# A change to a kernel

A Trainium2 kernel in raw Bass. Each change is traced through the code before it is run; then its result is given, and at the end why.

## The inputs

The reference program's inputs, by name, type and shape:

~~~text
x: float32 [8, 512, 256]
ctx_1024: float32 [8, 512, 256]
mask_BxS2_ff0: float32 [8, 512]
mask_Bx1xS_if1: int32 [8, 1, 512]
g_xattn: float32 [2]
g_ffn: float32 [2]
L0_xattn_Wq: float32 [256, 256]
L0_xattn_bq: float32 [256]
L0_xattn_Wk: float32 [256, 256]
L0_xattn_bk: float32 [256]
L0_xattn_Wv: float32 [256, 256]
L0_xattn_bv: float32 [256]
L0_xattn_Wp: float32 [256, 256]
L0_xattn_bp: float32 [256]
L0_ffn_gate_weight: float32 [32, 256]
L0_ffn_gate_up_proj: float32 [32, 384, 256]
L0_ffn_down_proj: float32 [32, 256, 192]
L1_xattn_Wq: float32 [256, 256]
L1_xattn_bq: float32 [256]
L1_xattn_Wk: float32 [256, 256]
L1_xattn_bk: float32 [256]
L1_xattn_Wv: float32 [256, 256]
L1_xattn_bv: float32 [256]
L1_xattn_Wo: float32 [256, 256]
L1_xattn_bo: float32 [256]
L1_ffn_wg: float32 [256, 8]
L1_ffn_w1: float32 [8, 256, 1024]
L1_ffn_b1: float32 [8, 1024]
L1_ffn_w2: float32 [8, 1024, 256]
L1_ffn_b2: float32 [8, 256]
~~~

## The kernel

This version passes the check below. Parts that the changes do not touch are left out, as marked.

~~~python
from contextlib import ExitStack
import concourse.bass as bass
from concourse import mybir
from concourse.alu_op_type import AluOpType as ALU
F32 = mybir.dt.float32
BF16 = mybir.dt.bfloat16
U32 = mybir.dt.uint32
I32 = mybir.dt.int32
ACT = mybir.ActivationFunctionType
AX = mybir.AxisListType
P = 128
B, S, D = 8, 512, 256
T = B * S
# ... lines 14 to 35 left out
def sb(c, ctx, name, shape, dt=F32):
    return ctx.enter_context(c.nc.sbuf_tensor(name, shape, dt))
class Semaphores:
# ... lines 39 to 45 left out
    def __exit__(self, *_):
# ... lines 47 to 58 left out
def pipeline(eng, n_items, prologue, iteration):
    prologue((0, 0))
    iteration((0, 0), (0, 1))
    with eng.Fori(1, n_items // 2) as it:
        iteration((it - 1, 1), (it, 0))
        iteration((it, 0), (it, 1))
    iteration((n_items // 2 - 1, 1), None)
def constants(c, g_xattn, g_ffn, table, rows1, x1, x3):
    nc, ctx = c.nc, c.ctx
    c.ident = sb(c, ctx, "ident", [P, P])
    c.identb = sb(c, ctx, "identb", [P, P], BF16)
    c.before = sb(c, ctx, "before", [P, P], BF16)
    c.onesb = sb(c, ctx, "onesb", [P, P], BF16)
# ... lines 72 to 100 left out
def constants_vector(c, dve, ii, empty):
    dve.memset(c.onesb[:, :], 1.0)
# ... lines 103 to 121 left out
def constants_gpsimd(c, pool, ii):
    pool.memset(c.ident[:, :], 0.0)
    pool.memset(c.identb[:, :], 0.0)
# ... lines 125 to 145 left out
    for m in (c.ident, c.identb):
# ... lines 147 to 157 left out
N_MX, N_ST = 2, 3
TRIPS = {
# ... lines 160 to 166 left out
    43: ("v", 2, 1, 0, 1), 45: ("lg", -1, 0, 0, 0), 47: ("v", 2, 1, 1, 1), 51: ("q", 3, 0, 0, 1), 52: ("rank", -1, 0, 0, 0),
    53: ("q", 3, 0, 1, 1), 55: ("o", 0, 2, 0, 0), 56: ("q", 3, 1, 0, 1), 60: ("q", 3, 1, 1, 1)}
PER_ITEM = {"x": 2, "q": 2, "c": 2, "k": 2, "v": 2, "o": 4, "n": 2, "p": 2, "y": 2, "lg": 1, "rank": 1, "shift": 2, "list": 1}
TWO_PARTS = ("q", "k", "v", "p")
BANK = {(kind, t): bank for kind, _, t, _, bank in TRIPS.values()}
# ... lines 172 to 202 left out
class Layer:
    def __init__(self, c, ctx, layer):
        t_ = lambda name, shape, dt=F32: sb(c, ctx, f"{name}_{layer}", shape, dt)
        sem = lambda n: ctx.enter_context(c.nc.semaphore(f"{n}_{layer}"))
# ... lines 207 to 214 left out
        if layer:
            self.mask3 = t_("mask3", [P, B * S], BF16)
            self.maskc = t_("maskc", [P, B * NT])
# ... lines 218 to 244 left out
def attention(c, layer, a, x_in, ctx_in, mask, wq, bq, wk, bk, wv, bv, wp, bp, wroute, x_out, rows,
# ... lines 246 to 248 left out
    E = E0 if layer == 0 else E1
# ... lines 250 to 260 left out
    MAX_BANKS = shared_banks() if causal else whole_banks()
    N_MAX = len(MAX_BANKS)
# ... lines 263 to 271 left out
    with ExitStack() as ctx:
        t_ = lambda name, shape, dt=F32: sb(c, ctx, f"{name}_{layer}", shape, dt)
        phase_sems = ctx.enter_context(Semaphores(nc))
        sem = lambda n: phase_sems(f"{n}_{layer}")
# ... lines 276 to 322 left out
        bank_ = lambda n: ctx.enter_context(nc.psum_tensor(f"{n}_{layer}", [P, 512], F32))
        work = [bank_(f"work{i}") for i in range(N_BANK)]
        mxb = [bank_(f"mxb{i}") for i in range(N_MX)]
        stb = [bank_(f"stb{i}") for i in range(N_ST)]
        ob = bank_("ob")
        if layer == 0:
            route_nat, bv3 = pt[0:E0, 0, 0:D], pt[:, 0, D:D + 3 * NC].rearrange("p (c r) -> p c r", c=NC)
            mrow = pt[0:B, 1, :]
            mparts = pt[0:B, 2:4, :].rearrange("p n s -> p (n s)").bitcast(BF16)[:, 0:3 * S].rearrange("p (r s) -> p r s", r=3)
# ... lines 332 to 335 left out
        names = ("x_in", "c_in", "res_in", "parts_out", "x_out", "scat0", "scat1", "shift_in0", "shift_in1",
                 "max_full", "max_free", "st_full", "st_free", "pt_free", "ob_evac",
# ... lines 338 to 344 left out
        stack_in = [[sem(f"stack_in{i}_{g}") for g in range(GROUPS)] for i in range(2)]
        N_STACK = 16 * (13 if causal else 12)
        block = ctx.enter_context(nc.Block(no_gpsimd_drain=True))
        ITERATIONS = range(-2, B + 2)
        FRONT = ("x", "q", "c", "k", "v")
        def item(it, k):
            return it + k if 0 <= it + k < B else None
        def bank_of(kind, t, b=None):
# ... lines 353 to 358 left out
        def max_bank(n, u):
            i = MAX_NO[u]
            if n == 0 and i < EARLY:
                ring = (*mxb, *stb)
                return ring[i % len(ring)], i - len(ring) + 1
            return mxb[i % N_MX], N_MAX * n + i - N_MX + 1
# ... lines 365 to 382 left out
        def _(sp):
# ... lines 384 to 449 left out
            if layer == 0:
                sp.wait_ge(a.m_rdy, 6)
                sp.dma_start(mask_dram.rearrange("r b s -> b r s"), mparts).then_inc(a.m_out, 16)
                sp.wait_ge(s["blank_rdy"], 1)
                sp.dma_start(slots.rearrange("(p h) o -> p (h o)", p=P), stored[:, :]).then_inc(s["blank_out"], 16)
            first_store()
            if layer == 0:
                sp.wait_ge(a.m_out, 16)
                sp.wait_ge(a.w_ones, 32)
            for g in range(GROUPS):
                stack(0, g)
                if g == 0:
                    load_x(2)
            if layer == 0:
                sp.dma_start(kst[1][ROW_SHIFT:ROW_SHIFT + 3, :, :], ones).then_inc(a.w_ones1, 16)
                sp.dma_start(qst[1][ROW_MASK:ROW_MASK + 3, :, :], ones).then_inc(a.w_ones1, 16)
                empty_store(c, sp, empty)
            load_residual(0)
            for it in ITERATIONS:
                prev, cur, nxt, nn, n3 = (item(it, k) for k in range(-1, 4))
                nn = nn or None
                if nxt:
                    stack(nxt, 3)
                if nn is not None and nn + 1 < B:
                    load_ctx(nn + 1)
                if cur is not None:
                    shift(cur, 1)
                if n3 is not None and 2 < n3 + 1 < B:
                    load_x(n3 + 1)
                if nn is not None:
                    parts_store(nn)
                    stack(nn, 0)
                if nxt == 0:
                    shift(nxt, 0)
                if prev is not None:
                    store(prev)
                if nn is not None:
                    stack(nn, 1)
                if prev is not None and cur is not None:
                    load_residual(cur)
                if nxt:
                    shift(nxt, 0)
                if nn is not None:
                    stack(nn, 2)
                if ffn and cur == B - 1:
                    sp.wait_ge(s["st_full"], N_SCORE * (B - 1))
                    for src, dst in zip(ffn, (a.w1, a.w2, a.b1, a.b2)):
                        sp.dma_start(dst, src, allow_slow_non_contiguous=True).then_inc(s["ffn_in"], 16)
                if layer == 0 and prev is not None:
                    store_rows(prev)
                if layer == 0 and cur == 0:
                    sp.wait_ge(c.empty_out, 16)
                if layer == 0 and cur is not None:
                    for dst in c.spares[cur::B]:
                        sp.dma_start(dst, c.blank[0:dst.shape[0], 0:dst.shape[1]]).then_inc(c.empty0, 16)
            if ffn:
                sp.wait_ge(s["ffn_in"], 64)
            if layer == 0:
                for par in range(2):
                    sp.wait_ge(s[f"scat{par}"], 16 * NSCAT * (LISTED // 2))
                sp.dma_start(stored[:, :], slots.rearrange("(p h) o -> p (h o)", p=P)).then_inc(s["stored_in"], 16)
                sp.wait_ge(s["stored_in"], 16)
            sp.wait_ge(s["x_out"], 16 * B)
            if layer == 0:
                sp.wait_ge(c.empty_out, 16)
                sp.wait_ge(a.w_ones1, 32)
                sp.wait_ge(s["row_out"], 16 * B)
                sp.wait_ge(c.empty0, 16 * len(c.spares))
# ... lines 518 to 523 stand in the diff
                bank = t if kind in ("q", "v") and b == 0 else BANK[kind, t]
                if held[bank]:
                    before, value = held[bank]
                    pe.wait_ge(evac[before], value)
                held[bank] = (kind, PER_ITEM[kind] * (b - LISTED if kind == "list" else b) + t + 1)
            def trip(kind, b, t, part):
                out = bank_of(kind, t, b)
                if part == 0:
                    bank_free(kind, b, t)
                if kind == "x" or kind == "c":
                    if t == 0:
                        if kind == "x":
                            pe.wait_ge(s["xn_rdy"], b + 1)
                        else:
                            pe.wait_ge(s["c_in"], 16 * (b + 1))
                    src = xn if kind == "x" else crow
                    for i in range(NT):
                        done = pe.transpose(out[:, i * P:(i + 1) * P], src[:, i, t * P:(t + 1) * P], c.ident[:, :])
                elif kind == "q":
                    if t == 0 and part == 0:
                        pe.wait_ge(evac["x"], 2 * b + 2)
                        if layer == 0 and b == 0:
                            pe.wait_ge(a.w_in, 32)
                    done = pe.matmul(out[:, :], wq_s[:, part, t * P:(t + 1) * P], xT[:, part, :],
                                     start=part == 0, stop=part == 1 and not layer)
                    if layer and part == 1:
                        done = pe.matmul(out[:, :], bq3[:, t * P:(t + 1) * P], mask3[:, b * S:(b + 1) * S], start=False, stop=True)
                elif kind == "k":
                    if t == 0 and part == 0:
                        pe.wait_ge(evac["c"], 2 * b + 2)
                        if layer == 0 and b == 0:
                            pe.wait_ge(a.b_in, 48)
                    done = pe.matmul(out[:, :], wk_s[:, part, t * P:(t + 1) * P], cT[:, part, :], start=part == 0, stop=part == 1)
                elif kind == "v":
                    tt = 2 * t + part
                    for ci in range(NC):
                        done = pe.matmul(out[:, part * D:(part + 1) * D], cT[:, ci, tt * P:(tt + 1) * P], wv_s[:, ci, :],
                                         start=ci == 0, stop=ci == NC - 1)
                elif kind == "o":
                    pe.wait_ge(s["ob_evac"], 4 * b + t + 1)
                    for i in range(NT):
                        done = pe.transpose(out[:, i * P:(i + 1) * P], oT[t % 2][:, i * P:(i + 1) * P], c.ident[:, :])
                elif kind == "n":
                    if t == 0:
                        pe.wait_ge(evac["o"], 4 * b + 4)
                    for i in range(NT):
                        done = pe.transpose(out[:, i * P:(i + 1) * P], on[:, i, t * P:(t + 1) * P], c.ident[:, :])
                elif kind == "p":
                    if t == 0 and part == 0:
                        pe.wait_ge(evac["n"], 2 * b + 2)
                    tt = 2 * t + part
                    for ci in range(NC):
                        pe.matmul(out[:, part * D:(part + 1) * D], onT[:, ci, tt * P:(tt + 1) * P], wp_s[:, ci, :],
                                  start=ci == 0, stop=False)
                    done = pe.matmul(out[:, part * D:(part + 1) * D], c.onesb[:, :], bp3[:, :], start=False, stop=True)
                elif kind == "y":
                    if t == 0:
                        pe.wait_ge(s["row_rdy"], b + 1)
                    for i in range(NT):
                        done = pe.transpose(out[:, i * P:(i + 1) * P], rowb[b % N_ROW][:, i, t * P:(t + 1) * P], c.ident[:, :])
                elif kind == "lg":
                    pe.wait_ge(evac["y"], 2 * b + 2)
                    for i in range(NT):
                        for ci in range(NC):
                            done = pe.matmul(out[:, i * E:(i + 1) * E], yT[:, ci, i * P:(i + 1) * P], wr_s[:, ci, :],
                                             start=ci == 0, stop=ci == NC - 1)
                elif kind == "rank":
                    pe.wait_ge(s["sel_rdy"], b + 1)
                    for k in range(NSEL):
                        for i in range(NT + 1):
# ... lines 594 to 596 left out
                            for ii in range(i):
                                done = pe.matmul(out[:, o:o + E], c.onesb[:, :], sel[:, k, ii, :],
                                                 start=i == NT and ii == 0, stop=ii == i - 1)
                elif kind == "list":
                    pe.wait_ge(s["lo_rdy"], 4 * (b - LISTED) + part + 1)
                    for k in range(8):
                        done = pe.matmul(out[:, N_HI * part:N_HI * (part + 1)], lo1[part % 2][:, k, :], hv[part % 2][:, k, :],
                                         start=k == 0, stop=k == 7)
                else:
                    pe.wait_ge(s["mrdy"], 2 * b + t + 1)
                    for qt in range(NT):
                        done = pe.matmul(out[0:3 * HALF, qt * P:(qt + 1) * P],
                                         m3[t][:, qt, :, :].rearrange("p r h -> p (r h)"), c.identb[:, :], start=True, stop=True)
                if part == 1 or kind not in TWO_PARTS:
                    done.then_inc(full[kind], 1)
            def maxima(n, u):
                par = n % 2
                rows_used = STACK + 3 if causal else STACK
                if u % 16 == 0:
                    pe.wait_ge(stack_in[par][u // 16], N_STACK * (n // 2 + 1))
                    if n == 0 and u == 0:
                        pe.wait_ge(a.w_ones, 32)
                        if causal:
                            pe.wait_ge(a.w_put, 1)
                    if causal and n == 1 and u == 0:
                        pe.wait_ge(a.w_ones1, 32)
                if u not in MAX_BANKS:
                    return
                bank, freed = max_bank(n, u)
                wait(pe, s["max_free"], freed)
                for h, qt, at in MAX_BANKS[u]:
                    out, nk = bank[:, at:at + k_to(qt)], k_to(qt)
                    last = pe.matmul(out, qst[par][0:rows_used, h, qt * P:(qt + 1) * P], kst[par][0:rows_used, h, 0:nk],
                                     start=True, stop=not causal)
                    if causal:
                        last = pe.matmul(out[:, nk - P:nk], c.identb[:, :], c.hide_max[:, :], start=False, stop=True)
                last.then_inc(s["max_full"], 1)
            def scores(b, u):
                par = b % 2
                if u % 32 == 0:
                    pe.wait_ge(s[f"shift_in{u // 32}"], 48 * (b + 1))
                if u not in SCORE_BANKS:
                    return
                no = N_SCORE * b + SCORE_NO[u]
                if no == 0:
                    pe.wait_ge(s["max_free"], EARLY)
                wait(pe, s["st_free"], no - N_ST + 1)
                bank = stb[no % N_ST]
                for h, kt, at in SCORE_BANKS[u]:
                    to = at if PACKED else q_from(kt)
                    last = pe.matmul(bank[:, to:to + S - q_from(kt)], kst[par][0:ROWS, h, kt * P:(kt + 1) * P],
                                     qst[par][0:ROWS, h, q_from(kt):S], start=True, stop=not causal)
                    if causal:
                        last = pe.matmul(bank[:, to:to + P], c.identb[:, :], c.hide_st[:, :], start=False, stop=True)
                last.then_inc(s["st_full"], 1)
            def values(b, g, call):
                at = sorted(VALUE_CALLS)[call]
                if g == 0 and call == 0:
                    pe.wait_ge(evac["v"], 2 * b + 2)
                scored = sum(u < 16 * (g + 1) and u // 16 == g and {kt for _, kt, _ in SCORE_BANKS[u]} <= USED[at] for u in SCORE_BANKS)
                pe.wait_ge(s["st_free"], N_SCORE * b + N_SCORE // GROUPS * g + scored)
                if call == 0:
                    wait(pe, s["ob_evac"], 4 * b + g)
                for kt in VALUE_CALLS[at]:
                    for j in range(4):
                        last = pe.matmul(ob[32 * j:32 * j + 32, q_from(kt):S], va[b % 3][:, kt, 4 * g + j, :],
                                         weights_of(b, g, kt, j), start=kt == 0, stop=kt == VALUE_CALLS[max(VALUE_CALLS)][-1],
                                         tile_position=(0, 32 * j))
# ... lines 665 to 673 stand in the diff
                    last = pe.transpose(stb[0][:, cc * E0:(cc + 1) * E0], route_nat[:, cc * P:(cc + 1) * P], c.ident[0:E0, 0:E0])
                last.then_inc(a.w_t, 1)
                pe.wait_ge(a.bv_rdy, 2)
                for ci in range(NC):
                    last = pe.matmul(ob[0:3, 0:D], bv3[:, ci, :], wp_s[:, ci, :], start=ci == 0, stop=ci == NC - 1)
                last.then_inc(a.bv_out, 1)
            if layer == 0:
                pe.wait_ge(c.tables, 2)
            first()
            if layer == 0:
                set_up()
            for it in ITERATIONS:
                prev, cur, nxt = (item(it, k) for k in range(-1, 2))
                if it == 0:
                    pe.wait_ge(a.va_ones, 1)
                    if layer == 0:
                        pe.wait_ge(c.made, 1)
                        pe.wait_ge(a.b_chain, N_SPLIT + 2)
                for u in range(STEPS):
                    if cur is not None:
                        scores(cur, u)
                    if u < BEHIND and cur is not None:
                        maxima(cur, u + STEPS - BEHIND)
                    if u >= BEHIND and nxt is not None:
                        maxima(nxt, u - BEHIND)
                    for call, at in enumerate(sorted(VALUE_CALLS)):
                        if u == at - 16 and prev is not None:
                            values(prev, GROUPS - 1, call)
                        if u >= at and (u - at) % 16 == 0 and cur is not None:
# ... lines 703 to 708 stand in the diff
        def _(act):
            def exps(b, u):
                if u not in SCORE_BANKS:
                    return
                no = N_SCORE * b + SCORE_NO[u]
                if PACKED and u % 16 in (0, 7):
                    wait(act, s["pt_free"], N_CALL * b + u // 16 * 2 - (1 if u % 16 == 0 else 0))
                if not PACKED and u % 4 == 0:
                    last = quad(b, u) - PT_SLOTS // 4
                    wait(act, s["pt_free"], last // (4 // len(VALUE_CALLS)) + 1)
                act.wait_ge(s["st_full"], no + 1)
                q0 = 0 if PACKED else q_from(SCORE_BANKS[u][0][1])
                act.activation(pt[:, slot(b, u), q0:S], stb[no % N_ST][:, q0:S], ACT.Exp, scale=SCALE).then_inc(s["st_free"], 1)
            def outputs(b, g):
                act.wait_ge(s["pt_free"], N_CALL * b + len(VALUE_CALLS) * (g + 1))
                wait(act, full["o"], 4 * b + g - 1)
                act.activation(oT[g % 2][:, :], ob[:, :], ACT.Copy).then_inc(s["ob_evac"], 1)
            def evacuate(kind, b, t):
                src = bank_of(kind, t, b)
                act.wait_ge(full[kind], 2 * b + t + 1)
                if kind == "x":
                    wait(act, full["q"], 2 * b)
                    act.activation(xT[:, t, :], src[:, :], ACT.Copy).then_inc(evac["x"], 1)
                elif kind == "c":
                    wait(act, full["v"], 2 * b)
                    act.activation(cT[:, t, :], src[:, :], ACT.Copy).then_inc(evac["c"], 1)
                elif kind == "n":
                    wait(act, full["p"], 2 * b)
                    act.activation(onT[:, t, :], src[:, :], ACT.Copy).then_inc(evac["n"], 1)
                elif kind == "y":
                    wait(act, full["lg"], b)
                    act.activation(yT[:, t, :], src[:, :], ACT.Copy).then_inc(evac["y"], 1)
                elif kind == "v":
                    if t == 0 and b == 0:
                        act.wait_ge(a.va_ones, 1)
                    if layer == 0 and t == 0 and 0 < b < 3:
                        act.wait_ge(a.va_ones, b + 1)
                    if t == 0 and b > 2:
                        act.wait_ge(s["pt_free"], N_CALL * (b - 2))
                    act.activation(va[b % 3][:, 2 * t:2 * t + 2, :, 0:DH],
                                   src[:, :].rearrange("p (t h d) -> p t h d", t=2, h=HEADS), ACT.Copy).then_inc(evac["v"], 1)
                else:
                    side = 0 if kind == "q" else 1
                    if t == 0:
                        wait(act, s["parts_out"], 16 * b)
                        if b == 1:
                            act.wait_ge(s["k_out"], 16)
                    if layer and side == 0:
                        hi = act.activation(parts[:, 0, 0, t, :], src[:, :], ACT.Copy)
                        done = act.activation(qk[:, 0, t, :], src[:, :], ACT.Copy)
                    else:
                        bias = (bq_s, bk_s)[side][:, t:t + 1]
                        hi = act.activation(parts[:, side, 0, t, :], src[:, :], ACT.Identity, bias=bias)
                        done = act.activation(qk[:, side, t, :], src[:, :], ACT.Identity, bias=bias)
                    if t == 1:
                        hi.then_inc(s["hi_" + kind], 1)
                    done.then_inc(evac[kind], 1)
            def norm1_apply(n, i):
                if i == 0:
                    act.wait_ge(s["rstd_rdy"], n + 1)
                    wait(act, full["x"], 2 * n)
                last = act.activation(xn[:, i, :], xin[:, i, :], ACT.Identity, bias=shift1[:, i:i + 1], scale=rstd[:, i:i + 1])
                if i == NT - 1:
                    last.then_inc(s["xn_rdy"], 1)
            def norm2_apply(b, i):
                if i == 0:
                    act.wait_ge(s["rstd2_rdy"], b + 1)
# ... lines 776 to 817 left out
            for it in ITERATIONS:
                prev, cur, nxt, nn, n3 = (item(it, k) for k in range(-1, 4))
                nn = nn or None
                if layer == 0 and it == 0:
# ... lines 822 to 824 left out
                for u in range(STEPS):
# ... lines 826 to 845 left out
                    if u in TRIPS:
                        kind, k, t, part, _ = TRIPS[u]
                        ours = kind in ("x", "c", "n", "y") or kind in ("q", "k", "v") and part == 1
                        if ours and item(it, k) is not None and (kind not in FRONT or item(it, k) > 0):
                            evacuate(kind, item(it, k), t)
        @block.vector
        def _(dve):
# ... lines 853 to 863 left out
            def maxima(n, u):
                got, _ = max_bank(n, u)
                dve.wait_ge(s["max_full"], N_MAX * n + MAX_NO[u] + 1)
                (h, qt, _), *others = MAX_BANKS[u]
# ... lines 868 to 873 left out
                last.then_inc(s["max_free"], 1)
            def shift_part(n, hf, r):
                heads = slice(HALF * hf, HALF * hf + HALF)
                link, at = s[f"mchain{hf}"], 4 * n + 2 * r
                if r == 0:
                    dve.wait_ge(s["max_free"], N_MAX * n + N_MAX // 2 * (hf + 1))
# ... lines 880 to 915 left out
            def route(b, link):
                lg = bank_of("lg", 0)[:, 0:NT * E].rearrange("p (t e) -> p t e", t=NT)
# ... lines 918 to 920 left out
                if link == 0:
                    dve.wait_ge(full["lg"], b + 1)
                    last = dve.tensor_reduce(lmx[:, :], lg, AX.X, ALU.max)
                elif link == 1:
                    dve.tensor_tensor(lgs[:, :, :], lg, bc(lmx[:, :]), ALU.subtract).then_inc(s["lg_rdy"], 1)
                    dve.wait_ge(s["lg_rdy"], b + 1)
                    dve.sem_inc(evac["lg"], 1)
# ... lines 928 to 1087 left out
            for it in ITERATIONS:
                done, prev, cur, nxt, nn, n3 = (item(it, k) for k in range(-2, 4))
                for u in range(STEPS):
                    if layer == 0 and it == -2 and u == 14:
# ... lines 1092 to 1138 left out
            if token is not None:
                dve.wait_ge(s["lchain"], B - LISTED)
                dve.scalar_tensor_tensor(out=part_[:, :, :], in0=listed[:, :, :], scalar=0.0, in1=c.tile_no[:, :].rearrange("p (t h) -> p t h", t=NT),
                                         op0=ALU.is_gt, op1=ALU.mult).then_inc(s["lchain"], 1)
                dve.wait_ge(s["lchain"], B - LISTED + 1)
                dve.tensor_tensor(listed[:, :, :], listed[:, :, :], part_[:, :, :], ALU.add).then_inc(s["lchain"], 1)
                dve.wait_ge(s["lchain"], B - LISTED + 2)
                dve.tensor_reduce(found[:, :], listed[:, :, :].rearrange("p t h -> p h t"), AX.X, ALU.add).then_inc(s["lchain"], 1)
                dve.wait_ge(s["lchain"], B - LISTED + 3)
                dve.wait_ge(s["stored_in"], 16)
                dve.tensor_tensor(found[:, :], found[:, :], stored[:, :], ALU.add).then_inc(s["lchain"], 1)
                dve.wait_ge(s["lchain"], B - LISTED + 4)
                dve.scalar_tensor_tensor(out=missing[:, :], in0=found[:, :], scalar=0.0, in1=c.spare1[:, :],
                                         op0=ALU.is_equal, op1=ALU.mult).then_inc(s["lchain"], 1)
                dve.wait_ge(s["lchain"], B - LISTED + 5)
                dve.scalar_tensor_tensor(out=token[:, :], in0=found[:, :], scalar=-1.0, in1=missing[:, :],
                                         op0=ALU.add, op1=ALU.add).then_inc(s["lchain"], 1)
            if tot0 is not None:
                dve.wait_ge(evac["rank"], B)
# ... lines 1158 to 1167 left out
        def _(pool):
# ... lines 1169 to 1218 left out
            for it in ITERATIONS:
                done, prev, nn, n3 = item(it, -2), item(it, -1), item(it, 2), item(it, 3)
                nn = nn or None
                for u in range(STEPS):
                    if layer == 0 and it == -2 and u == 15:
# ... lines 1224 to 1242 left out
            if layer:
                for par in range(2):
                    pool.wait_ge(s[f"scat{par}"], 16 * NSCAT * (B // 2))
def experts0(c, table, gate_up, down, x, token, a, mask, wq, bq, wk, bk, wv, bv, wp, bp, wroute):
# ... lines 1247 to 1251 left out
    with ExitStack() as ctx:
# ... lines 1253 to 1270 left out
        bank = [ctx.enter_context(nc.psum_tensor(f"e0_bank{i}", [P, 512], F32)) for i in range(7)]
        x_b, gu_b, dn_b, g_b, u_b, y_b = bank[0], bank[1:3], bank[3], bank[4], bank[5], bank[6]
# ... lines 1273 to 1278 left out
        mcol_i, mcol = t_("mcol_i", [B * NT, P], I32), t_("mcol", [B * NT, P])
        block = ctx.enter_context(nc.Block(no_gpsimd_drain=True))
        @block.sync
        def _(sp):
# ... lines 1283 to 1293 left out
                    for b_, s_ in ((bp, b_f[0]), (bq, b_f[1])):
                        sp.dma_start(s_[:, :], b_.partition_broadcast(3)).then_inc(a.b_in, 16)
                    sp.dma_start(mrow_i, mask.partition_broadcast(3)).then_inc(a.b_in, 16)
                    sp.dma_start(mcol_i[:, :], mask.rearrange("(n p) -> n p", p=P)).then_inc(a.b_in, 16)
                    sp.dma_start(a.wr[:, :, :], wroute.rearrange("(c p) e -> p c e", p=P)).then_inc(a.b_in, 16)
                if e == 2:
                    sp.wait_ge(a.stack_ones, 1)
                    for i in range(2):
                        sp.dma_start(a.kst[i][STACK:STACK + 3, :, :], a.m3T[0][0:3, :].unsqueeze(1).to_broadcast([3, HEADS, S])).then_inc(a.w_ones, 16)
            sp.wait_ge(a.w_ones, 32)
        @block.tensor
        def _(pe):
            def set_up(e):
                m = e - 4
                wait(pe, a.w_put, m)
                if m < 4:
                    pe.wait_ge(a.w_in, 64)
                    for co in range(NC):
                        for ci in range(NC):
                            last = pe.transpose(put_b[:, ci * D + co * P:ci * D + (co + 1) * P], nat[m][:, co, ci * P:(ci + 1) * P], c.ident[:, :])
                    last.then_inc(a.w_t, 1)
                elif m == 4:
                    pe.wait_ge(a.m_t, 2)
                    pe.transpose(put_b[:, 0:B * NT], mcol[:, :], c.ident[0:B * NT, 0:B * NT]).then_inc(a.w_t, 1)
                else:
                    pe.wait_ge(a.bv_rdy, 1)
                    for ci in range(NC):
                        last = pe.matmul(put_b[0:3, 0:D], bv3[:, ci, :], a.wp[:, ci, :], start=ci == 0, stop=ci == NC - 1)
                    last.then_inc(a.bv_out, 1)
            def turn(e):
                par = e % 2
                pe.wait_ge(rows_in[e % N_ROW], 16 * TILES * (e // N_ROW + 1))
                wait(pe, s["x_evac"], e)
                for cc in range(NC):
                    for i in range(TILES):
                        last = pe.transpose(x_b[:, cc * CAP0 + i * P:cc * CAP0 + (i + 1) * P],
                                            row[e % N_ROW][:, i, cc * P:(cc + 1) * P], c.ident[:, :])
                last.then_inc(s["x_full"], 1)
                pe.wait_ge(weights_in[par], 80 * (e // 2 + 1))
                for cc in range(NC):
                    wait(pe, s[("gu0_evac", "gu1_evac")[cc]], e)
                    for q in range(3):
                        last = pe.transpose(gu_b[cc][:, q * P:(q + 1) * P], gu_nat[par][:, q, cc * P:(cc + 1) * P], c.ident[:, :])
                    last.then_inc(s["gu_full"], 1)
                wait(pe, s["dn_evac"], e)
                for f, n_f in ((0, P), (1, FR)):
                    for cc in range(NC):
                        last = pe.transpose(dn_b[0:n_f, f * D + cc * P:f * D + (cc + 1) * P],
                                            dn_nat[par][:, cc, f * P:f * P + n_f], c.ident[:, :])
                last.then_inc(s["dn_full"], 1)
            def up(e):
                par = e % 2
                pe.wait_ge(s["x_evac"], e + 1)
                pe.wait_ge(s["gu0_evac"], e + 1)
                pe.wait_ge(s["gu1_evac"], e + 1)
                wait(pe, s["h_done"], e)
                for q, out in ((0, g_b[:, 0:CAP0]), (2, g_b[:, CAP0:2 * CAP0]), (1, u_b[:, 0:CAP0])):
                    for ci in range(NC):
                        last = pe.matmul(out, guT[par][:, ci, q, :], xT[par][:, ci, :], start=ci == 0, stop=ci == NC - 1)
                    if q > 0:
                        last.then_inc(s["up_full"], 1)
            def down_(e):
                pe.wait_ge(s["h_done"], e + 1)
                pe.wait_ge(s["dn_evac"], e + 1)
                wait(pe, s["y_done"], e)
                for i in range(TILES):
                    for f in range(2):
# ... lines 1361 to 1366 stand in the diff
                if e + 1 < E0:
                    turn(e + 1)
                if e > 0:
                    down_(e - 1)
                if 4 <= e < 10:
                    set_up(e)
            down_(E0 - 1)
        @block.scalar
        def _(act):
            def evac(e):
                act.wait_ge(s["gu_full"], 2 * e + 1)
                wait(act, s["up_full"], 2 * (e - 1))
                act.activation(guT[e % 2][:, 0, :, :].rearrange("p q f -> p (q f)"), gu_b[0][:, 0:3 * P], ACT.Copy).then_inc(s["gu0_evac"], 1)
                act.wait_ge(s["dn_full"], e + 1)
                wait(act, s["y_full"], e - 2)
                act.activation(dnT[e % 3][:, 0, :], dn_b[:, 0:D], ACT.Copy)
                act.activation(dnT[e % 3][0:FR, 1, :], dn_b[0:FR, D:2 * D], ACT.Copy).then_inc(s["dn_evac"], 1)
            evac(0)
            for e in range(E0):
                act.wait_ge(s["up_full"], 2 * e + 1)
                act.activation(sg[:, 0, :], g_b[:, 0:CAP0], ACT.Silu)
                act.activation(sg[0:FR, 1, :], g_b[FR:P, CAP0:2 * CAP0], ACT.Silu).then_inc(s["silu_done"], 1)
                if e + 1 < E0:
                    evac(e + 1)
        @block.vector
        def _(dve):
            def evac(e):
                dve.wait_ge(s["x_full"], e + 1)
                wait(dve, s["up_full"], 2 * (e - 1))
                dve.tensor_copy(xT[e % 2][:, :, :].rearrange("p c s -> p (c s)"), x_b[:, :]).then_inc(s["x_evac"], 1)
                dve.wait_ge(s["gu_full"], 2 * e + 2)
                dve.tensor_copy(guT[e % 2][:, 1, :, :].rearrange("p q f -> p (q f)"), gu_b[1][:, 0:3 * P]).then_inc(s["gu1_evac"], 1)
            def hidden(e):
                dve.wait_ge(s["silu_done"], e + 1)
                dve.wait_ge(s["up_full"], 2 * e + 2)
                wait(dve, s["y_full"], e - 1)
                dve.tensor_tensor(h[e % 2][:, 0, :], u_b[:, 0:CAP0], sg[:, 0, :], ALU.mult)
                dve.tensor_tensor(h[e % 2][0:FR, 1, :], g_b[0:FR, CAP0:2 * CAP0], sg[0:FR, 1, :], ALU.mult).then_inc(s["h_done"], 1)
            def result(e):
                dve.wait_ge(s["y_full"], e + 1)
                wait(dve, added[(e - 3) % 2], 16 * TILES * ((e - 3) // 2 + 1))
                for i in range(TILES):
                    last = dve.tensor_scalar(y[e % 3][:, i, :], y_b[:, i * D:(i + 1) * D], row[e % N_ROW][:, i, D + e:D + e + 1],
                                             c.gates[:, 2:3], ALU.mult, ALU.mult)
                last.then_inc(s["y_done"], 1)
            def set_up(e):
                if e == 0:
                    dve.memset(a.m3T[0][:, :], 1.0).then_inc(a.stack_ones, 1)
                elif e < 4:
                    dve.memset(a.va[e - 1][:, :, :, :], 1.0)
                    if e == 1:
                        dve.memset(a.bq3[:, :], 0.0)
                        dve.memset(a.bp3[:, :], 0.0)
                    if e == 2:
                        dve.memset(a.mask3[:, :], 0.0).then_inc(a.zeroed, 1)
                    if e == 3:
                        dve.sem_inc(a.va_ones, 1)
                        dve.wait_ge(a.b_in, 112)
                        dve.tensor_copy(bv3[:, :, :], a.bv[:, :].unsqueeze(2).to_broadcast([P, NC, 3]))
                        dve.tensor_scalar(mcol[:, :], mcol_i[:, :], 0.0, None, ALU.not_equal).then_inc(a.m_t, 1)
                        dve.wait_ge(a.zeroed, 1)
                        dve.tensor_scalar(a.mask3[0:3, :], mrow_i, 0.0, None, ALU.not_equal).then_inc(a.m_t, 1)
                elif e < 7:
                    dve.wait_ge(a.w_t, e - 3)
                    dve.tensor_copy((a.wq, a.wk, a.wv)[e - 4][:, :, :], put_b[:, :].rearrange("p (c n) -> p c n", c=NC)).then_inc(a.w_put, 1)
                elif e == 7:
                    dve.wait_ge(a.w_t, 4)
                    dve.tensor_scalar(a.wp[:, :, :], put_b[:, :].rearrange("p (c n) -> p c n", c=NC), c.gates[:, 1:2], None, ALU.mult).then_inc(a.w_put, 1)
                elif e == 8:
                    dve.wait_ge(a.w_t, 5)
                    dve.tensor_copy(a.maskc[:, :], put_b[:, 0:B * NT]).then_inc(a.w_put, 1)
# ... lines 1438 to 1465 left out
        def _(pool):
# ... lines 1467 to 1488 left out
def experts1(c, a, rows, w1, w2, x, out):
# ... lines 1490 to 1492 left out
    with ExitStack() as ctx:
# ... lines 1494 to 1503 left out
        w1_s, w2_s = [a.w1, t_("w1", [P, NC, F1])], [a.w2, t_("w2", [P, HC, D])]
        xT = two("xT", [P, NC, CAP1])
        h = a.h
        y = two("y", [P, TILES, D])
        sums = t_("sums", [P, TILES, D])
        b1_e = two("b1_e", [P, HC])
        b1_s, b2_s, gidx = a.b1, a.b2, a.gidx
        gidx_e = two("gidx_e", [P, TILES], U32)
        wcol, token = two("wcol", [P, TILES]), two("token", [P, TILES], U32)
        hb = [ctx.enter_context(nc.psum_tensor(f"e1_h_bank{i}", [P, 512], F32)) for i in range(4)]
        yb = [ctx.enter_context(nc.psum_tensor(f"e1_y_bank{i}", [P, 512], F32)) for i in range(2)]
        xb = ctx.enter_context(nc.psum_tensor("e1_x_bank", [P, 512], F32))
        at = lambda per, b, extra=0: count(per, b[0], b[1], extra)
        block = ctx.enter_context(nc.Block())
        @block.sync
        def _(sp):
            def first(n):
                pass
            def load(n):
                par = n[1]
                e = n[0] * 2 + n[1]
                wait_apart(sp, s["y_full"], at(4, n, -4), s["passed"])
                sp.dma_start(w1_s[par][:, :, :], w1[bass.ds(e, 1)].rearrange("o (c p) f -> p (o c) f", p=P)).then_inc(weights_in[par], 16)
                sp.dma_start(w2_s[par][:, :, :], w2[bass.ds(e, 1)].rearrange("o (c p) d -> p (o c) d", p=P)).then_inc(weights_in[par], 16)
            def iteration(cur, nxt):
                if nxt:
                    load(nxt)
            pipeline(sp, E1, first, iteration)
            sp.wait_ge(s["added"], 16 * TILES * (E1 - 1))
            sp.dma_start(out, x[0:T, :]).then_inc(s["copied"], 16)
            sp.wait_ge(s["copied"], 16)
            sp.wait_ge(s["written"], 16 * TILES)
        @block.tensor
        def _(pe):
            def turn(n, k):
                par, cc, hf = n[1], k % 2, k // 2
                if cc == 0:
                    pe.wait_ge(rows_in[par][hf], n[0] * HALF_IN + HALF_IN)
                wait(pe, s["x_evac"], at(4, n, k))
                for i in range(4):
                    last = pe.transpose(xb[:, i * P:(i + 1) * P], row[par][:, 4 * hf + i, cc * P:(cc + 1) * P], c.ident[:, :])
                last.then_inc(s["x_full"], 1)
            def up(b, blk, k0, k1):
                par = b[1]
                if k0 == 0 and blk == 0:
                    wait(pe, weights_in[par], b[0] * 32 + 32 * par)
                if k0 == 0:
                    pe.wait_ge(s["x_evac"], at(4, b, 2 * blk + 2))
                for k in range(k0, k1):
                    q = 8 * blk + k
                    wait(pe, s[("act_h", "dve_h")[q % 2]], at(8, b, q // 2 - 1))
                    for ci in range(NC):
                        last = pe.matmul(hb[q % 4][:, :], w1_s[par][:, ci, k * P:(k + 1) * P],
                                         xT[par][:, ci, blk * HALF:(blk + 1) * HALF], start=ci == 0, stop=ci == NC - 1)
                    last.then_inc(s["h_full"], 1)
            def down(b, blk, nxt=None):
                par = b[1]
                pe.wait_ge(s["act_h"], at(8, b, 4 * blk + 4))
                pe.wait_ge(s["dve_h"], at(8, b, 4 * blk + 4))
                for t in range(2):
                    trip = 2 * blk + t
                    wait(pe, s["y_evac"], at(4, b, trip - 1))
                    for i in range(2):
                        for k in range(HC):
                            last = pe.matmul(yb[t][:, i * D:(i + 1) * D], h[blk][:, k, (2 * t + i) * P:(2 * t + i + 1) * P],
                                             w2_s[par][:, k, :], start=k == 0, stop=k == HC - 1)
                        if i == 1:
                            last.then_inc(s["y_full"], 1)
# ... lines 1572 to 1577 stand in the diff
                for k in range(2, 4):
                    turn(n, k)
            def iteration(cur, nxt):
                up(cur, 1, 0, HC)
                down(cur, 0, nxt)
                if nxt:
                    up(nxt, 0, 0, HC)
                down(cur, 1)
            pipeline(pe, E1, prologue, iteration)
        @block.scalar
        def _(act):
            def evac(n, k):
                par, cc, hf = n[1], k % 2, k // 2
                act.wait_ge(s["x_full"], at(4, n, k + 1))
                act.activation(xT[par][:, cc, hf * HALF:(hf + 1) * HALF], xb[:, :], ACT.Copy).then_inc(s["x_evac"], 1)
            def hidden(b, blk, ks):
                par = b[1]
                if blk == 0:
                    act.wait_ge(s["small"], at(1, b, 1))
                for k in ks:
                    q = 8 * blk + k
                    act.wait_ge(s["h_full"], at(16, b, q + 1))
                    act.activation(h[blk][:, k, :], hb[q % 4][:, :], ACT.Relu, bias=b1_e[par][:, k:k + 1]).then_inc(s["act_h"], 1)
            def prologue(n):
                for k in range(2):
                    evac(n, k)
                hidden(n, 0, (0, 2, 4, 6))
                for k in range(2, 4):
                    evac(n, k)
            def iteration(cur, nxt):
                hidden(cur, 1, (0, 2, 4, 6))
                if nxt:
                    for k in range(4):
                        evac(nxt, k)
                    hidden(nxt, 0, (0, 2, 4, 6))
            pipeline(act, E1, prologue, iteration)
        @block.vector
        def _(dve):
            def pick(n):
                par = n[1]
                e = n[0] * 2 + n[1]
                for half in rows_in[par]:
                    wait(dve, half, n[0] * HALF_IN)
                wait(dve, s["act_h"], at(8, n, -8))
                dve.tensor_copy(gidx_e[par][:, :].unsqueeze(1), gidx[:, bass.ds(e, 1), :]).then_inc(s["picked"], 1)
                dve.tensor_copy(b1_e[par][:, :].unsqueeze(1), b1_s[:, bass.ds(e, 1), :]).then_inc(s["small"], 1)
            def gates(n):
                par = n[1]
                e = n[0] * 2 + n[1]
                for half in rows_in[par]:
                    dve.wait_ge(half, n[0] * HALF_IN + HALF_IN)
                wait(dve, s["added"], at(16 * TILES, n, -16 * TILES))
                dve.tensor_copy(token[par][:, :], row[par][:, :, D])
                dve.tensor_scalar(wcol[par][:, :].unsqueeze(2), row[par][:, :, bass.ds(e + (D + 1), 1)],
                                  c.gates[:, 3:4], None, ALU.mult).then_inc(s["picked"], 1)
            def hidden(b, blk, ks):
                par = b[1]
                if blk == 0:
                    dve.wait_ge(s["small"], at(1, b, 1))
                for k in ks:
                    q = 8 * blk + k
                    dve.wait_ge(s["h_full"], at(16, b, q + 1))
                    dve.tensor_scalar(h[blk][:, k, :], hb[q % 4][:, :], b1_e[par][:, k:k + 1], 0.0, ALU.add, ALU.max).then_inc(s["dve_h"], 1)
            def result(b, blk, last=False):
                par = b[1]
                e = b[0] * 2 + b[1]
                if blk == 0:
# ... lines 1645 to 1675 left out
        def _(pool):
# ... lines 1677 to 1712 left out
def program(nc, a, out):
    with ExitStack() as ctx:
# ... lines 1715 to 1722 left out
        mask_dram = dram("mask_parts", (3, B, S), BF16)
# ... lines 1724 to 1743 left out
def kernel(**inputs):
# ... lines 1745 to 1753 left out
    out = nc.dram_tensor("out_x", (B, S, D), F32, kind="ExternalOutput").ap()
# ... lines 1755 to 1757 left out
~~~

## The check

Each version is built for the chip and then run in the instruction-level simulator with its race detector on. The run must end, and the outputs must be finite and agree with the reference within bounds. A version can fail by a data race, a semaphore race, a deadlock, NaN or inf, wrong values, a read of memory that it has not written, or a refusal by the build. The simulator fills memory that was never written with NaN and refuses most reads of bytes that still belong to an earlier tile. The race detector takes semaphore waits and drains, with what follows from them, as order. Queue order serves between TensorE's matmuls and transposes, except in the row-tile case below; on another engine it does not order a compute instruction's write after an earlier compute instruction's read, whatever the distance. It also counts as data races, when nothing orders them, two engines on one PSUM bank and 32-partition quadrant, reads included; two matmuls from different row tiles of one tiling mode into one bank and quadrant; and two Pool instructions in which different Q7 cores both read or both write the same 16 partitions, the cores being counted from each operand's start partition. A wait on an engine's compute instruction covers its earlier compute instructions. Most reads of SBUF or PSUM bytes last written under another tensor's name are refused, padding included.

## Change 1, to the kernel above

~~~diff
--- before.py
+++ after.py
@@ -518,6 +518,9 @@
         @block.tensor
         def _(pe):
             held = [None] * N_BANK
+            def keep(n, bank):
+                for _ in range(n):
+                    pe.matmul(bank[:, 0:P], c.identb[:, :], c.identb[:, :], start=True, stop=True)
             def bank_free(kind, b, t):
                 if kind == "k" and b == 0:
                     return
@@ -665,9 +668,12 @@
                 last.then_inc(s["pt_free"], 1)
             def first():
                 for kind in ("c", "k", "x", "q", "v"):
+                    if kind == "c":
+                        keep(30 if layer == 0 else 60, mxb[0])
                     for t in range(2):
                         for part in range(2 if kind in TWO_PARTS else 1):
                             trip(kind, 0, t, part)
+                keep(140, mxb[0])
             def set_up():
                 pe.wait_ge(a.l_in, 80)
                 for cc in range(NC):
@@ -703,6 +709,9 @@
                             values(cur, (u - at) // 16, call)
                     if u in TRIPS:
                         kind, k, t, part, _ = TRIPS[u]
+                        if it >= B and item(it, k) == B - 1 and part == 0:
+                            pe.wait_ge(s["max_free"], N_MAX * B)
+                            keep({"n": 10, "p": 10 * (t == 0), "y": 90 * (t == 0), "lg": 10}.get(kind, 0), mxb[0])
                         if item(it, k) is not None and (kind != "list" or layer == 0 and item(it, k) >= LISTED) and (kind not in FRONT or item(it, k) > 0):
                             trip(kind, item(it, k), t, part)
         @block.scalar
@@ -1361,6 +1370,8 @@
                         last = pe.matmul(y_b[:, i * D:(i + 1) * D], h[e % 2][:, f, i * P:(i + 1) * P], dnT[e % 3][:, f, :],
                                          start=f == 0, stop=f == 1)
                 last.then_inc(s["y_full"], 1)
+            for _ in range(70):
+                pe.matmul(y_b[:, 0:P], c.identb[:, :], c.identb[:, :], start=True, stop=True)
             turn(0)
             for e in range(E0):
                 up(e)
@@ -1572,6 +1583,8 @@
                         if nxt:
                             turn(nxt, 2 * t + i)
             def prologue(n):
+                for _ in range(110):
+                    pe.matmul(hb[3][:, 0:P], c.identb[:, :], c.identb[:, :], start=True, stop=True)
                 for k in range(2):
                     turn(n, k)
                 up(n, 0, 0, HC)
~~~

### Trace

1. Hunks in order.
 - Hunk 1 defines `keep(n, bank)`: n matmuls with `c.identb` as both operands, writing `bank[:, 0:P]`.
 - Hunk 2 puts `keep(30 or 60, mxb[0])` ahead of the "c" trips and `keep(140, mxb[0])` after the "v" trips of `first()`.
 - Hunk 3, in the tail, adds a wait on `max_free` for `N_MAX * B` and up to 90 writes to `mxb[0]`.
 - Hunk 4 adds 70 matmuls into `y_b[:, 0:P]` before `turn(0)` in `experts0`.
 - Hunk 5 adds 110 matmuls into `hb[3][:, 0:P]` at the head of the `experts1` prologue.
 - No hunk adds an increment or an SBUF write.

2. Operand legality. `c.identb` is `[P, P]` BF16 in SBUF. The stationary operand is 128x128, the moving operand is 128x128, and the output is 128 fp32 columns, 512 bytes of a 2048-byte bank. The output is fp32 in PSUM. Inputs are 0 or 1, so results are finite. With 128 rows in each operand there is one full row tile, so no row-tile clash arises among these writes.

3. Is `c.identb` complete before the first `keep` in layer 0? Pool writes it with `pool.memset(c.identb[:, :], 0.0)` and then in `for m in (c.ident, c.identb):`. PE executes `pe.wait_ge(c.tables, 2)` before `first()`. The increments of `c.tables` are in left-out lines, so the count is not directly seen. There is printed evidence: among the original early uses are the `shift` trips, which multiply by `c.identb`. For item 0 sync issues `shift(nxt, 0)` at it = -1, so that trip's matmul runs before the `pe.wait_ge(c.made, 1)` at it = 0. The passing code therefore needs `c.identb` finished without `c.made`. Another chain through DVE's `mrdy` remains conceivable, so this is a residual risk. In later phases the setup is far behind; the it = 0 wait on `c.made` has passed on PE.

4. Early `keep(30/60, mxb[0])`. It is the first PSUM work of PE in this attention block. `mxb[0]` is read only after `max_full` increments, or as a possible home of an item-0 trip, and neither has been produced. The neighbouring trips write elsewhere or follow in the same PE queue. PE against PE is covered by queue order. For layer 1 the bank's earlier owner belongs to the previous `Block`, whose end the original `first()` also depends on: its trips write PSUM at once with no semaphore against the old phase.

5. `keep(140, mxb[0])`: can another engine be reading `mxb[0]`? `bank_free` returns early for `kind == "k" and b == 0`, so item 0's k lives outside the two work banks. The body of `bank_of` is left out. Suppose k uses `mxb[0]`. Then ACT reads it in `evacuate("k", 0, 0)`, and a PE write must come after that.
 - x in work banks waits for c's evacuation.
 - q t = 0 and t = 1 wait for `evac["x"]` at 2.
 - v b = 0 uses bank t, held by `("q", t + 1)`, so v waits for `evac["q"]` at 1 and then 2.
 ACT's evacuation of q comes after that of k if ACT follows PE's order c, k, x, q, v. The item-0 calls are in the left-out lines 776 to 817, but `evacuate` on ACT handles both kinds. A wait on ACT's q evacuation covers earlier ACT instructions, k's reads included. By the time PE reaches the 140 matmuls it has passed `evac["q"] >= 2`. In that case the bank is free.

6. After those 140, does a bank value get lost? `maxima(0, u)` writes its range with `start=True` in `mxb[0]`, then increments `max_full`; DVE reads only after `max_full`. The fill precedes it in the PE queue. `set_up` writes `stb[0]` and `ob`, which are other banks. The written bits of `mxb[0]` are cleared again by each `start=True`, and causal accumulation follows its own start. No accumulation group is open in `mxb[0]` at the fill.

7. Tail wait, with B = 8. `max_free` is incremented once by each DVE `maxima`, so the final count is N_MAX * 8. PE issues item 7's maxima at it = 6 (as nxt) and it = 7 (as cur, u < BEHIND). At it = 8 all are issued. The DVE calls are in left-out lines, but item 7's shift needs `max_free >= N_MAX * 7 + N_MAX // 2 * (hf + 1)`. For hf = 1 that is N_MAX * 8 if N_MAX is even. `scores(7)` waits for `shift_in1` at 48 * 8, which depends on that shift. So PE could not have finished iteration 7 without DVE reaching the total. The wait is satisfied before it = 8 and cannot deadlock. It also is the order against DVE's last read of `mxb[0]`.

8. Tail triggers. `item(8, k) == 7` means k = -1: y, lg, rank and others of that offset. n gives 10, p 10 at t = 0, y 90 at t = 0, lg 10, others 0. At it = 9 only k = -2 gives item 7. Each `keep` is ahead of `trip`, on part 0 only, so it never falls between the two halves of a p bank. The q and k groups that do span parts never reach item 7 at it >= 8, since k is positive. No other kind lives in `mxb[0]`: `bank_free` exempts only item-0 k from the work-bank ledger. The order of `held` is untouched.

9. `experts0`: `y_b` is `bank[6]`. DVE's `result(0)` reads it after `y_full >= 1`, which comes from `down_(0)`, behind the 70 in PE's queue. `down_` writes each D-wide range with `start=f == 0`, so leftovers vanish. `put_b` is allocated in left-out lines, outside the seven names in `bank`; even if shared, these 70 come first.

10. `experts1`: `pipeline` calls `prologue((0, 0))` once, outside `Fori`. The first real writer of `hb[3]` is q = 3 in `up(n, 0, 0, HC)`, with all 512 columns under `start=ci == 0`. DVE reads it after `h_full >= 4`. The 110 fills precede this, and `x_evac` counts do not change. No loop register or semaphore base is touched.

11. Weighing. The fills write banks with no live data and add only one satisfied wait. The riskiest access is the 140-fold write of `mxb[0]`, closed by `pe.wait_ge(evac[before], value)` for v over q. The next is the early read of `c.identb`, closed by `pe.wait_ge(c.tables, 2)`. Both depend partly on left-out lines. If either failed it would be a data race or, for `c.identb`, perhaps a read of memory that it has not written. The forecast is a pass.

Verdict before the run: it passes the check (chance of passing: 84 in 100).

### Result

The version passed the check. It also gave the right result on a Trainium2 chip.

## Why change 1 passed

A near version read memory that it had not written, or went out of bounds:

~~~text
RuntimeError: Attempt to read data for sbuf tensor onesb (id: 9) accessed memory that's uninitialized
~~~

From that version to this one:

~~~diff
--- before.py
+++ after.py
@@ -521,5 +521,5 @@
             def keep(n, bank):
                 for _ in range(n):
-                    pe.matmul(bank[:, 0:P], c.identb[:, :], c.onesb[:, :], start=True, stop=True)
+                    pe.matmul(bank[:, 0:P], c.identb[:, :], c.identb[:, :], start=True, stop=True)
             def bank_free(kind, b, t):
                 if kind == "k" and b == 0:
@@ -1372,5 +1372,5 @@
                 last.then_inc(s["y_full"], 1)
             for _ in range(70):
-                pe.matmul(y_b[:, 0:P], c.identb[:, :], c.onesb[:, :], start=True, stop=True)
+                pe.matmul(y_b[:, 0:P], c.identb[:, :], c.identb[:, :], start=True, stop=True)
             turn(0)
             for e in range(E0):
@@ -1585,5 +1585,5 @@
             def prologue(n):
                 for _ in range(110):
-                    pe.matmul(hb[3][:, 0:P], c.identb[:, :], c.onesb[:, :], start=True, stop=True)
+                    pe.matmul(hb[3][:, 0:P], c.identb[:, :], c.identb[:, :], start=True, stop=True)
                 for k in range(2):
                     turn(n, k)
~~~

The easiest place to break is the start of layer 0's `first()`. There `keep(30 if layer == 0 else 60, mxb[0])` is almost the first PE work, behind only `pe.wait_ge(c.tables, 2)`. The operand must be written by then. In this version it is `c.identb`, filled by Pool in `constants_gpsimd`, and the simulator accepted the read.

The near version differs only in the moving operand, `c.onesb[:, :]`. Its message says that a read of `onesb` met uninitialized memory. `onesb` has another writer, `dve.memset(c.onesb[:, :], 1.0)` in `constants_vector`, which that wait evidently does not cover. The message names no instruction; the read is likely the first `keep`. The increments of `c.tables` are not printed. The old uses of `c.onesb` that are printed, in "p" and "rank", need attention results of an item. They are likely protected by `pe.wait_ge(c.made, 1)` at `it == 0`.

The rule, from the check and the message, is that an operand of a plain matmul must be written before its first read, whether or not its value matters. The written values do no harm. Real groups restart with `start=True`, `start=f == 0` or `start=ci == 0`, which clears the written bits as the PSUM page states. In the tail, `pe.wait_ge(s["max_free"], N_MAX * B)` puts the fills after DVE's last read of `mxb[0]`.

The trace in hindsight. The forecast was right. Step 3 decided it: it asked whether `c.identb` is complete after `c.tables`, and steps 5 and 7 closed the bank reads. One detail of step 4 is false: the original `first()` does not write PSUM at once, since its first trip, "c", waits for `s["c_in"]`, and the new `keep` stands ahead of that wait. Step 3's point that item 0's first shift trip runs before the wait on `c.made` also follows from PE's own order, though it does not show which wait covers `identb`: `scores(0, 0)` waits for `shift_in0` at `it == 0`, so item 0's first shift trip stands earlier in the queue. Steps 3, 5, 7, 8 and 9 rested partly on left-out lines: the increments of `c.tables`, `bank_of` and ACT's first evacuations, an even `N_MAX`, unprinted `TRIPS` entries, and `put_b`. The pass settles for the simulator that `identb` is ready and that no fill races with a reader. The chip's right result is a separate observation.

To carry over. When dummy matmuls are added ahead of a kernel's first real work, find the writer of each operand and check that a wait already passed covers that writer; readiness of one constant need not show that another, written by a different engine, is ready.
